# A change to a kernel

A Trainium2 kernel in raw Bass. Each change is traced through the code before it is run; then its result is given, and at the end why.

## The inputs

The reference program's inputs, by name, type and shape:

~~~text
x: float32 [4, 512, 512]
fside_BxSxS_0: float32 [4, 512, 512]
cond_512: float32 [4, 128]
L0_cond_w: float32 [512]
L0_cond_u: float32 [512]
L0_ffn_rms_weight: float32 [512]
L0_ffn_router_w: float32 [512, 8]
L0_ffn_w_gate: float32 [8, 512, 256]
L0_ffn_w_up: float32 [8, 512, 256]
L0_ffn_w_down: float32 [8, 256, 512]
L0_ffn_sw_gate: float32 [512, 256]
L0_ffn_sw_up: float32 [512, 256]
L0_ffn_sw_down: float32 [256, 512]
L1_cond_w: float32 [512]
L1_cond_u: float32 [512]
L1_ffn_gate_w: float32 [32, 512]
L1_ffn_w1: float32 [32, 512, 352]
L1_ffn_w2: float32 [32, 352, 512]
L1_ffn_w3: float32 [32, 512, 352]
L1_ffn_sw1: float32 [512, 704]
L1_ffn_sw2: float32 [704, 512]
L1_ffn_sw3: float32 [512, 704]
~~~

## The kernel

This version passes the check below. Parts that the changes do not touch are left out, as marked.

~~~python
from contextlib import ExitStack
import concourse.bass as bass
from concourse import mybir
P = 128
T = 2048
D = 512
NT = T // P
ROWS = T + 512
CAP = 512
F32 = mybir.dt.float32
F16 = mybir.dt.float16
I32 = mybir.dt.int32
U32 = mybir.dt.uint32
ALU = mybir.AluOpType
ACT = mybir.ActivationFunctionType
AX_X = mybir.AxisListType.X
XS = 8.0
WS = 64.0
UN = 1.0 / (XS * WS)
E30 = 10686474581524.463
EXPERTS = (8, 32)
TOPK = (2, 6)
INNER = (256, 352)
NKS = (2, 3)
NB0, NB1 = 39, 128
# ... lines 26 to 32 stand in the diff
    if n < S1:
        return "routed", 0, n - R0
    if n < R1:
        return "shared", 1, n - S1
    return "routed", 1, n - R1
def finished(n):
    what, l, j = kind(n)
# ... lines 40 to 42 left out
def xslot(n):
    what, l, j = kind(n)
    if l == 0:
        return n
    return S1 + j // 2 if what == "shared" else 71 + j
def pieces():
# ... lines 49 to 55 stand in the diff
            out.append((1, e, c * 1088, 1088, (m % SLOTS1) * 4352 + c * 1088, "pool" if pool else "dve"))
    return out
PIECES = pieces()
def place1(e):
    return ((e + 2 if e < 32 else e - 32) % SLOTS1) * 4352
def low_count(k):
# ... lines 62 to 75 stand in the diff
    yield "k_load", 0
    yield "k_load", 1
    yield "w_load", 0
# ... lines 79 to 83 left out
    def first_half(u, inner):
        yield "k_fwd", u
        if u + 1 < 32:
# ... lines 87 to 93 stand in the diff
        yield "k_max", u
# ... lines 95 to 100 stand in the diff
    half = [32]
    def after_unit(h):
# ... lines 103 to 107 left out
    def next_half(inner=()):
        h = half[0]
        if h >= 64:
            yield from inner
            return
        half[0] += 1
        if h % 2 == 0:
            yield from first_half(h // 2, inner)
        else:
# ... lines 117 to 128 stand in the diff
        def gates():
            for i in now:
                yield "gate", i
            for i in now:
# ... lines 133 to 203 stand in the diff
        for g in range(4):
            if s == 4 * g + 5:
                yield "r_top", 4 + g
# ... lines 207 to 216 stand in the diff
            yield "f_turn", f - 1
            yield "f_lo", f - 1
# ... lines 219 to 224 stand in the diff
                yield "h_turn", n - 1
            if 0 <= b < 32:
# ... lines 227 to 234 stand in the diff
                if h == 0 and s == 4 * g + 5:
                    yield "r_pos", 4 + g
# ... lines 237 to 247 stand in the diff
        yield "gather", R1 + j
    yield "turn", R1
# ... lines 250 to 265 left out
    yield "end", 0
def outputs():
    had, out = {}, []
# ... lines 269 to 277 stand in the diff
    with ExitStack() as ctx:
        ctx.enter_context(nc.allow_low_precision(reason="sums of at most 16 ones are exact in float16"))
        def sb(name, shape, dt=F32):
# ... lines 281 to 288 stand in the diff
        psG = [[ctx.enter_context(nc.psum_tensor(f"psG{a}{c}", [P, 512], F32)) for c in range(2)] for a in range(2)]
        psX = ctx.enter_context(nc.psum_tensor("psX", [P, 512], F32))
        psH = ctx.enter_context(nc.psum_tensor("psH", [P, 512], F32))
        psO = [ctx.enter_context(nc.psum_tensor(f"psO{a}", [P, 512], F32)) for a in range(2)]
        C = sb("C", [P, 528])
        ident, iota, U32f, dconst, tid = C[:, 0:128], C[:, 128:256], C[:, 256:384], C[:, 384:512], C[:, 512:528]
        iota16 = sb("iota16", [P, 128], F16)
# ... lines 296 to 309 left out
        K = [sb(f"wkK{i}", [P, 512]) for i in range(2)]
        EK = sb("wkEK", [P, 512])
        EU = [sb(f"wkEU{i}", [P, 512]) for i in range(2)]
        EKV = sb("wkEKV", [P, 512])
# ... lines 314 to 328 stand in the diff
        lg = sb("lg", [P, 4, 32])
        mx = sb("mx", [P, 4, 8])
        ix = sb("ix", [P, 4, 8], U32)
        ixf = sb("ixf", [P, 4, 8])
        ex = sb("ex", [P, 4, 32])
        et = sb("et", [P, 4, 8])
        s1 = sb("s1", [P, 4, 1])
        s2 = sb("s2", [P, 4, 1])
# ... lines 337 to 341 left out
        Wd = [sb(f"Wd{i}", [P, 4, 32]) for i in range(2)]
        posb = sb("posb", [P, 16 * 8])
        gq = sb("gq", [P, 32])
        gi = sb("gi", [P, 32], I32)
        gj = sb("gj", [P, 32])
        qa = sb("qa", [P, 32])
        ja = sb("ja", [P, 32])
        cn = sb("cn", [P, 4, 8])
# ... lines 350 to 356 stand in the diff
              [pair(W[:, 26112:27136]) for W in (Whi, Wlo)]]
        idt = OT[:, 0:128]
# ... lines 359 to 370 stand in the diff
        d_add = [sem(f"d_add{i}") for i in range(4)]
        s_zero, s_c16, s_cs0, s_cs1, s_dec, s_one, s_gain, s_exw, s_half, s_rms, s_rw = (sem(n) for n in (
            "s_zero", "s_c16", "s_cs0", "s_cs1", "s_dec", "s_one", "s_gain", "s_exw", "s_half", "s_rms", "s_rw"))
        (k_ekr, k_eu, k_min, k_ekv, k_fd, k_fn, k_gd, k_gn, k_sd, k_sn, k_den, k_euv, k_max, k_num, k_rec, k_out,
# ... lines 375 to 385 stand in the diff
            "b_turned", "b_wsl", "b_hi", "b_lo", "b_gu", "b_tanh", "b_sil", "b_h", "b_ht", "b_hshi", "b_hslo",
            "b_down", "b_outv", "b_outa"))
        V, A, G, S, M = nc.vector, nc.scalar, nc.gpsimd, nc.sync, nc.tensor
        def bc(ap, shape):
            return ap.to_broadcast(shape)
# ... lines 391 to 393 left out
        def tile(f):
            return divmod(f, NT)
        def low(k):
            who, count = low_count(k)
# ... lines 398 to 413 left out
        def bank(o):
            return 0 if S1 <= o < 71 else o % 2
        def shared_of(o):
# ... lines 417 to 426 stand in the diff
        l_bank = [psG[1][1], psX]
        def k_ready(f):
# ... lines 429 to 432 left out
        def _(eng):
            def setup(_):
                for dst, src in ((C[:, :], cst), (sv[:, :], svec), (cnd[:, :, :], cond),
                                 (rw[0][:, :, :], rout), (rw[1][:, :, :], gatew)):
                    S.dma_start(dst, src).then_inc(d_const, 16)
            def dummies(_):
# ... lines 439 to 445 stand in the diff
                if n >= 2:
                    eng.wait_ge(k_euv, n - 1)
                    eng.wait_ge(k_ekv, n - 1)
                S.dma_start(K[n % 2][:, :], fT[c * P:c * P + P, b * 512:b * 512 + 512]).then_inc(d_k[n % 2], 16)
            def k_store(bb):
                b = BATCHES[bb][1]
                eng.wait_ge(k_rt, 4 * bb + 4)
                S.dma_start(BASE[(b - 2) * 512:(b - 1) * 512, :].rearrange("(q p) c -> p q c", p=P),
                            RT[b % 2][:, :, :]).then_inc(d_base[b % 2], 16)
            def k_back(i):
                eng.wait_ge(f_gate, NT + i - 8 + 1)
# ... lines 457 to 489 stand in the diff
                l, e, c0, cw, at, who = PIECES[k]
                if k >= 2:
                    eng.wait_ge(*low(k - 2))
                S.dma_start(ST[k % 2][:, 0:cw], WD[l][e][:, c0:c0 + cw]).then_inc(d_w[k % 2], 16)
            def down(n):
                what, l, j = kind(n)
                o, first, last = finished(n)
                if what == "shared" and last:
# ... lines 498 to 509 stand in the diff
        @block.gpsimd
        def _(eng):
            def k_mul(n):
# ... lines 513 to 516 left out
                G.tensor_tensor(EKV[:, :], EK[:, :], K[n % 2][:, :], ALU.mult).then_inc(k_ekv, 1)
            def k_num_(n):
# ... lines 519 to 522 left out
            def f_var_(f):
# ... lines 524 to 527 left out
            def w_lo(k):
# ... lines 529 to 533 left out
            def gather(n):
                what, l, j = kind(n)
# ... lines 536 to 573 stand in the diff
        @block.scalar
        def _(eng):
            def setup(_):
                eng.wait_ge(s_cs0, 1)
                A.activation(cs[:, 1, 0:4], cs[:, 0, 0:4], ACT.Exp, scale=-1.0).then_inc(s_cs1, 1)
                eng.wait_ge(d_const, 5 * 16)
                A.activation(cs[:, 6, :], sv[:, 0:8], ACT.Exp).then_inc(s_exw, 1)
# ... lines 581 to 602 left out
            def k_turn(n):
# ... lines 604 to 606 left out
                if 2 <= bb < 6:
                    eng.wait_ge(f_gate, 4 * (bb - 1))
                if n == 20:
                    eng.wait_ge(r_tab, 8)
                if bb >= 6:
                    eng.wait_ge(d_base[b % 2], 16)
# ... lines 613 to 628 stand in the diff
                bx = f_bank[l]
                eng.wait_ge(f_turned, f + 1)
                if f >= 1:
                    eng.wait_ge(f_lgm, f)
                A.copy(HT32[:, :], bx[:, :]).then_inc(f_ht, 1)
# ... lines 634 to 643 left out
            def r_top(g):
                l, b = divmod(g, 4)
                E, K_ = EXPERTS[l], TOPK[l]
# ... lines 647 to 682 left out
            def h_turn(n):
# ... lines 684 to 687 left out
                A.copy(HS[a][:, 0, 0:w], psH[:, 0:w]).then_inc(b_hshi, 1)
            def down(n):
                what, l, j = kind(n)
                if what == "shared":
# ... lines 692 to 701 stand in the diff
            for what, n in stages():
                if what in mine:
                    mine[what](n)
        @block.vector
        def _(eng):
            links = [0]
            def after(op):
                links[0] += 1
                op.then_inc(v_link, 1)
                eng.wait_ge(v_link, links[0])
# ... lines 712 to 778 left out
            def k_out_(n):
# ... lines 780 to 783 left out
                V.scalar_tensor_tensor(out=f[:, :], in0=f[:, :], scalar=cs[:, 5, b:b + 1], in1=FD[n % 2][:, :], op0=ALU.mult,
                                       op1=ALU.mult).then_inc(k_out, 1)
            def gate(f):
                l, i = tile(f)
                b, q = divmod(i, 4)
                eng.wait_ge(f_tanh, f + 1)
# ... lines 790 to 798 stand in the diff
            def f_lo_(f):
                l, i = tile(f)
                z = f if l == 0 else S1 + i
                eng.wait_ge(f_hi, f + 1)
                V.scalar_tensor_tensor(out=XSp[z % 4][:, 1, :], in0=f_bank[l][:, :], scalar=XS,
                                       in1=XSp[z % 4][:, 0, :], op0=ALU.mult, op1=ALU.subtract).then_inc(f_lo, 1)
            def logit(f):
                l, i = tile(f)
                E = EXPERTS[l]
                eng.wait_ge(f_lgm, f + 1)
                V.tensor_copy(lg[:, i % 4, 0:E], l_bank[l][:, 0:E]).then_inc(f_lg, 1)
            def choices(l, b):
                E, K_ = EXPERTS[l], TOPK[l]
                o = OH[:, b * 64:b * 64 + 64] if l == 0 else OH[:, 0:4 * K_ * E]
                return tuple(a.rearrange("p (q k e) -> p q k e", q=4, k=K_) for a in (o, OT[:, 0:4 * K_ * E]))
            def r_top(g):
# ... lines 815 to 838 left out
            def r_wts(g):
                l, b = divmod(g, 4)
                E, K_ = EXPERTS[l], TOPK[l]
                o, ot = choices(l, b)
                eng.wait_ge(r_ex, g + 1)
# ... lines 844 to 847 left out
                eng.wait_ge(r_et, g + 1)
                after(V.tensor_tensor(et[:, :, 0:K_], et[:, :, 0:K_], bc(s1[:, :, :], [P, 4, K_]), ALU.mult))
# ... lines 850 to 872 stand in the diff
                ks = slice(0, 4 * K_)
                after(V.tensor_reduce(gq[:, ks].rearrange("p (q k) -> p q k", q=4), ot, AX_X, ALU.add))
# ... lines 875 to 886 left out
            def hots(l, h):
                NB, K_ = (NB0, NB1)[l], TOPK[l]
                A16, B16 = AB[l][h % 2][:, 0], AB[l][h % 2][:, 1]
                if h >= 2:
# ... lines 891 to 900 stand in the diff
            def hot(h):
                hots(1, h)
            def rows(l, src, work):
                after(V.scalar_tensor_tensor(out=work, in0=src, scalar=0.0, in1=dconst[:, 0:src.shape[1]],
                                             op0=ALU.is_equal, op1=ALU.mult))
                V.scalar_tensor_tensor(out=idx[l][:, :], in0=src, scalar=-1.0, in1=work, op0=ALU.add,
                                       op1=ALU.add).then_inc(r_idx, 1)
            def table0(_):
# ... lines 909 to 919 left out
                eng.wait_ge(r_posr, 4)
# ... lines 921 to 923 left out
                after(V.tensor_reduce(gq[:, ks].rearrange("p (i k) -> p i k", i=16), ov, AX_X, ALU.add))
                split_slot(ks)
# ... lines 926 to 938 stand in the diff
                eng.wait_ge(r_tab, 8 + 24)
                rows(1, psO[1][:, 0:NB1], idt)
            def w_lo(k):
# ... lines 942 to 955 left out
            def turn(n):
# ... lines 957 to 971 stand in the diff
                                       op0=ALU.mult, op1=ALU.subtract).then_inc(b_lo, 1)
# ... lines 973 to 982 left out
            def h_turn(n):
# ... lines 984 to 986 left out
            def down(n):
                what, l, j = kind(n)
                o, first, last = finished(n)
# ... lines 990 to 1000 stand in the diff
                if what in mine:
                    mine[what](n)
        @block.tensor
        def _(eng):
            columns = {}
            seen = dict(logit=0, pos=0)
            def k_turn(n):
# ... lines 1008 to 1023 left out
            def f_turn(f):
                l, i = tile(f)
                bx = f_bank[l]
                if l == 0:
                    eng.wait_ge(f_norm, f + 1)
                else:
                    eng.wait_ge(f_gate, f + 1)
                    eng.wait_ge(b_lo, NB0)
                    logits_free()
# ... lines 1033 to 1039 stand in the diff
                E = EXPERTS[l]
                eng.wait_ge(f_ht, f + 1)
                if l == 1:
                    eng.wait_ge(f_lo, f + 1)
# ... lines 1044 to 1051 left out
            def r_pos_(g):
                l, b = divmod(g, 4)
                E = EXPERTS[l]
# ... lines 1055 to 1067 left out
                op.then_inc(r_pos, 1)
                seen["pos"] += 1
            def hots(l, h, out):
                A16, B16 = AB[l][h % 2][:, 0], AB[l][h % 2][:, 1]
                n, last = out.shape[1], (7, 23)[l]
                eng.wait_ge(r_hot, 8 * l + h + 1)
                for r in range(4):
# ... lines 1075 to 1081 stand in the diff
            def table0(_):
                logits_free()
                M.matmul(l_bank[0][:, 0:8], ones16[:, :], macc[4][:, 0:8], start=True, stop=True).then_inc(r_cnt, 1)
                eng.wait_ge(r_cni, 1)
                for h in range(8):
                    hots(0, h, l_bank[0][:, 0:NB0])
            def turn(n):
# ... lines 1089 to 1138 left out
            def h_turn(n):
# ... lines 1140 to 1146 left out
            def down(n):
# ... lines 1148 to 1150 left out
                eng.wait_ge(b_hslo, n + 1)
                if first:
# ... lines 1153 to 1159 stand in the diff
                off0 = 8 * INNER[l]
                for q in range(NK):
                    for x, half_ in ((0, Whi), (0, Wlo), (1, Whi)):
                        op = M.matmul(psO[bank(o)][:, :], HS[a][:, x, q * P:q * P + P],
                                      columns[n](half_, off0 + q * 512, 512),
# ... lines 1165 to 1172 stand in the diff
def kernel(**inputs):
# ... lines 1174 to 1210 left out
    for name, a in (("x", x), ("fT", fT), ("cst", cst), ("svec", svec), ("cond", cond),
                    ("rout", rout), ("gatew", gatew), ("W0", W0), ("W1", W1)):
        arrays[name] = a
        args.append(nc.dram_tensor(name, list(a.shape), mybir.dt.from_np(a.dtype), kind="ExternalInput").ap())
# ... lines 1215 to 1218 left out
~~~

## The check

Each version is built for the chip and then run in the instruction-level simulator with its race detector on. The run must end, and the outputs must be finite and agree with the reference within bounds. A version can fail by a data race, a semaphore race, a deadlock, NaN or inf, wrong values, a read of memory that it has not written, or a refusal by the build. The simulator fills memory that was never written with NaN and refuses most reads of bytes that still belong to an earlier tile.

## Change 1, to the kernel above

~~~diff
--- before.py
+++ after.py
@@ -26,7 +26,7 @@
 SLOTS1 = 6
 R0, S1, R1, NBLK = 16, 55, 87, 215
 BATCHES = ((0, 0), (0, 1), (0, 2), (0, 3), (1, 2), (1, 3), (1, 0), (1, 1))
-KX = 18
+KX = 16
 def kind(n):
     if n < R0:
         return "shared", 0, n
@@ -49,7 +49,7 @@
     out = []
     for e in (8, 0, 1, 2, 3, 4, 5, 6, 7):
         for c in range(3):
-            out.append((0, e, c * 1024, 1024, e * 3072 + c * 1024, "dve" if e == 8 else "pool"))
+            out.append((0, e, c * 1024, 1024, e * 3072 + c * 1024, "pool" if 3 <= len(out) < 14 else "dve"))
     for m, e in enumerate([32, 33] + list(range(32))):
         for c in range(4):
             pool = c % 2 == 1 if m < 2 else m < SLOTS1
@@ -62,14 +62,15 @@
     who = PIECES[k][5]
     return who, sum(p[5] == who for p in PIECES[:k + 1])
 def gate_step(i):
-    return i + 5 if i < 12 else 17 + (i - 12) // 2
+    return min(i + 5, 17)
 def stages():
     k = [0]
-    def weights(n, upto):
+    def weights(n, upto, later=False):
         while n > 0 and k[0] < upto:
             yield "w_load", k[0] + 1
             yield "w_hi", k[0]
-            yield "w_lo", k[0]
+            if not later:
+                yield "w_lo", k[0]
             k[0] += 1
             n -= 1
     yield "setup", 0
@@ -87,7 +88,7 @@
             yield "k_exp", u + 1
         yield from inner
         yield "k_bwd", u
-    def second_half(u):
+    def second_half(u, piece=None):
         yield "k_den", u
         if u + 1 < 32:
             yield "k_min", u + 1
@@ -95,6 +96,8 @@
         yield "k_num", u
         if u + 1 < 32:
             yield "k_mul", u + 1
+        if piece is not None:
+            yield "w_lo", piece
         if u + 2 < 32:
             yield "k_load", u + 2
         yield "k_rec", u
@@ -117,12 +120,12 @@
             yield from second_half(h // 2)
             yield from inner
             yield from after_unit(h)
-    for s in range(25):
+    for s in range(19):
         now = [i for i in range(NT) if gate_step(i) == s]
         turned = [i for i in range(NT) if gate_step(i) + 1 == s]
         b = s - 7
-        for g in range(4):
-            if s == gate_step(4 * g + 3) + 2:
+        for g in range(3):
+            if s == 4 * g + 10:
                 yield "r_top", g
         for i in turned:
             yield "f_scale", i
@@ -133,71 +136,84 @@
                 yield "f_sq", i
         if s < 16:
             yield from first_half(s, gates())
-        elif 17 <= s < 20:
-            yield from next_half(gates())
         else:
+            if s == 16:
+                yield "k_turn", 15
             yield from gates()
-        if 1 <= s <= 16:
+        if 1 <= s < 16:
             yield "k_turn", s - 1
         for i in turned:
             yield "row", i
-        for i in range(NT):
-            if max(gate_step(i) - 2, gate_step(i - 4) + 1 if i >= 4 else 0) == s and i >= 3:
+        for i in range(3, NT):
+            if min(i + 2, 15) == s:
                 yield "x_load", i
         for i in range(NT):
-            if max(gate_step(i) - 1, gate_step(i - 4) + 1 if i >= 4 else 0) == s:
+            if min(i + 4, 16) == s:
                 yield "f_tanh", i
         if s < 16:
-            yield from second_half(s)
-        if 0 <= b < NT:
+            yield from second_half(s, s - 2 if 5 <= s else None)
+        if b >= 0:
             yield "gu_pe", b
         for i in turned:
             yield "f_turn", i
             yield "f_lo", i
             yield "logit", i
-        if 0 <= b < NT:
+        if b >= 0:
             yield "gu", b
-        if 0 <= b - 1 < NT:
+        if b >= 1:
             yield "x2_load", b - 1
             yield "h_turn", b - 1
         for i in now:
             yield "f_var", i
         if s < 16:
             yield "k_out", s
-        if 0 <= b - 2 < NT:
+        if b >= 2:
             yield "down", b - 2
-        for g in range(4):
-            if s == gate_step(4 * g + 3) + 2:
+        for g in range(3):
+            if s == 4 * g + 10:
                 yield "r_pos", g
                 yield "r_wts", g
-        yield from weights(1 if s < 12 else 2, 27)
+        if s < 3:
+            yield from weights(1, 27)
+        elif 4 <= s < 15:
+            yield from weights(1, 27, later=True)
+        elif s >= 15:
+            yield from weights(2, 27)
         if s == 2:
             yield "dummies", 0
-        if s == 20:
-            yield "table0", 0
+    yield "r_top", 3
+    yield "gu_pe", 12
+    yield "r_pos", 3
+    yield "r_wts", 3
+    yield "table0", 0
     for j in range(3):
         yield "gather", R0 + j
-    yield from next_half()
-    yield "turn", R0
-    for j in range(NB0 + 2):
+    for j in range(-4, NB0 + 2):
         n = R0 + j
-        if n + 3 < S1:
+        if n >= R0 and n + 3 < S1:
             yield "gather", n + 3
-        if n + 1 < S1:
+        if R0 <= n + 1 < S1:
             yield "turn", n + 1
-        if n < S1:
+        if 12 < n < S1:
             yield "gu_pe", n
-        if j * 28 // 38 != (j - 1) * 28 // 38 or j >= 38:
+        if n < R0:
+            yield from weights(2, 27)
+        if j >= -2 and ((j + 2) * 32 // 42 != (j + 1) * 32 // 42 or j >= 39):
             yield from next_half()
         if n < S1:
             yield "gu", n
-        if 0 <= j - 1 < NB0:
+        if n - 1 < R0:
+            yield "x2_load", n - 1
+        if n - 1 < S1:
             yield "h_turn", n - 1
-        if 0 <= j - 2 < NB0:
+        if n - 2 < S1:
             yield "down", n - 2
-    for i in range(3):
-        yield "x_load", NT + i
+        if j >= 37:
+            yield "y_load", j - 37
+    for i in range(2):
+        yield "pick", i
     yield from weights(4, 51)
+    yield "x_sum", 0
     yield "f_tanh", NT
     for s in range(NT + 3):
         f = NT + s
@@ -207,10 +223,13 @@
         if s < NT:
             yield "gate", f
             yield "row", f
-        if s + 3 < NT:
-            yield "x_load", f + 3
         if s + 1 < NT:
+            yield "x_sum", s + 1
             yield "f_tanh", f + 1
+        if s + 2 < NT:
+            yield "pick", s + 2
+        if 4 <= s + 2 < NT:
+            yield "y_load", s + 2
         if s < 8:
             yield "k_back", s + 8
         if 1 <= s <= NT:
@@ -219,6 +238,7 @@
         for h in (0, 1):
             b = 2 * (s - 2) + h
             n = S1 + b
+            slot = 2 * s + h
             if 0 <= b < 32:
                 yield "gu_pe", n
             if 0 <= b - 1 < 32:
@@ -227,8 +247,9 @@
                 yield "gu", n
             if h == 0 and 1 <= s <= NT:
                 yield "logit", f - 1
-            if h == 0 and b >= 0 and b // 2 < NT:
-                yield "x2_load", S1 + b // 2
+            for g in range(3):
+                if 0 <= slot - 1 - 2 * (4 * g + 6) < 6:
+                    yield "hot_pe", 6 * g + slot - 1 - 2 * (4 * g + 6)
             if 0 <= b - 2 < 32:
                 yield "down", n - 2
             for g in range(4):
@@ -237,11 +258,12 @@
                     yield "r_wts", 4 + g
                 if h == 1 and s == 4 * g + 5:
                     yield "r_slot", g
-                if g < 3 and 4 * g + 6 <= s <= 4 * g + 8:
-                    yield "hot", 6 * g + 2 * (s - 4 * g - 6) + h
+                if g < 3 and 0 <= slot - 2 * (4 * g + 6) < 6:
+                    yield "hot", 6 * g + slot - 2 * (4 * g + 6)
                 if g == 3 and h == 1 and s == 18:
                     for q in range(6):
                         yield "hot", 18 + q
+                        yield "hot_pe", 18 + q
         yield from weights(2 if s < 4 else 1, 51)
     yield "table1", 0
     for j in range(3):
@@ -269,9 +291,9 @@
     for n in range(NBLK):
         o, _, last = finished(n)
         if last:
-            what = kind(n)[0]
-            had[what, o % 4] = had.get((what, o % 4), 0) + 1
-            out.append((what, had[what, o % 4]))
+            how = "add" if n >= R1 else "store"
+            had[how, o % 4] = had.get((how, o % 4), 0) + 1
+            out.append((how, had[how, o % 4]))
     return out
 OUT = outputs()
 def build(nc, xtok, fT, cst, svec, cond, rout, gatew, W0, W1, Y1):
@@ -281,8 +303,9 @@
             return ctx.enter_context(nc.sbuf_tensor(name, shape, dt))
         def sem(name):
             return ctx.enter_context(nc.semaphore(name))
-        X = [nc.dram_tensor(f"xrows{l}", [ROWS, D + EXPERTS[l]], F32, kind="Internal").ap() for l in range(2)]
-        Y0 = nc.dram_tensor("y0rows", [ROWS, D], F32, kind="Internal").ap()
+        X = [nc.dram_tensor(f"xrows{l}", [ROWS, D + 32 * l], F32, kind="Internal").ap() for l in range(2)]
+        SL = nc.dram_tensor("slots0", [NB0 * P, D], F32, kind="Internal").ap()
+        Y0 = nc.dram_tensor("y0rows", [T, D], F32, kind="Internal").ap()
         BASE = nc.dram_tensor("base1", [1024, D], F32, kind="Internal").ap()
         Y = [Y0, Y1]
         WD = [W0, W1]
@@ -314,15 +337,16 @@
         FD = [sb(f"wkFD{i}", [P, 512]) for i in range(2)]
         FN = [sb(f"wkFN{i}", [P, 512]) for i in range(2)]
         RT = [sb(f"RT{i}", [P, 4, 512]) for i in range(2)]
-        XR = [sb(f"XR{i}", [P, 512]) for i in range(4)]
         HT32 = sb("HT32", [P, 512])
         cnd = HT32[:, :].rearrange("p (b k) -> p b k", b=4)
         sm = sb("sm", [P, NT, 4])
         XSp = [sb(f"XSp{i}", [P, 2, 512], F16) for i in range(4)]
         XG = [sb(f"XG{i}", [P, D + 32]) for i in range(3)]
         zero, squares = XG[0], XG[2]
+        XR = [sb(f"XR{i}", [P, 512])[:, :] for i in range(4)] + [XG[i][:, 0:512] for i in range(2)]
+        X1 = [K[0], K[1], EU[0], EU[1], EK, EKV]
+        PK = [[FD[0], FN[0]], [FD[1], FN[1]]]
         WSL = sb("WSL", [P, 8])
-        jnk = sb("jnk", [P, 8])
         H32 = [sb(f"H32{i}", [P, 384]) for i in range(2)]
         HS = [sb(f"HS{i}", [P, 2, 384], F16) for i in range(2)]
         OB = [sb(f"OB{i}", [P, 512]) for i in range(4)]
@@ -350,7 +374,9 @@
         cni = sb("cni", [P, 8], I32)
         ebf = sb("ebf", [P, 39])
         ebi = sb("ebi", [P, 39], I32)
-        ohB = sb("ohB", [P, 39, 8], F16)
+        le = sb("le", [P, 39, 8], F16)
+        wk0 = sb("wk0", [P, NT, 2])
+        sl0 = sb("sl0", [P, 2 * NT], U32)
         def pair(ap):
             return ap.rearrange("p (a r n) -> p a r n", a=2, r=4)
         AB = [[pair(RT[1][:, i, :].bitcast(F16)) for i in range(2)],
@@ -359,12 +385,14 @@
         idx = [sb("idx0", [P, 39], U32), posb[:, :].bitcast(U32)]
         d_const, d_zero = sem("d_const"), sem("d_zero")
         d_k = [sem(f"d_k{i}") for i in range(2)]
-        d_x = [sem(f"d_x{i}") for i in range(4)]
+        d_x = [sem(f"d_x{i}") for i in range(6)]
+        d_y = [sem(f"d_y{i}") for i in range(6)]
+        d_pick = [sem(f"d_pick{i}") for i in range(2)]
         d_x2 = [sem(f"d_x2{i}") for i in range(4)]
         d_w = [sem(f"d_w{i}") for i in range(2)]
         d_g = [sem(f"d_g{i}") for i in range(3)]
-        d_row = [[sem(f"d_row{l}{i}") for i in range(4)] for l in range(2)]
-        d_gatew = [[sem(f"d_gatew{l}{i}") for i in range(2)] for l in range(2)]
+        d_row = [sem(f"d_row{i}") for i in range(6)]
+        d_gatew = [sem(f"d_gatew{i}") for i in range(2)]
         d_base = [sem(f"d_base{i}") for i in range(2)]
         d_back = [sem(f"d_back{i}") for i in range(8)]
         d_store = [sem(f"d_store{i}") for i in range(4)]
@@ -375,11 +403,11 @@
          k_turned, k_rt) = (sem(n) for n in (
              "k_ekr", "k_eu", "k_min", "k_ekv", "k_fd", "k_fn", "k_gd", "k_gn", "k_sd", "k_sn", "k_den", "k_euv",
              "k_max", "k_num", "k_rec", "k_out", "k_turned", "k_rt"))
-        f_tanh, f_gate, f_sq, f_var, f_pow, f_norm, f_turned, f_ht, f_hi, f_lo, f_lgm, f_lg = (sem(n) for n in (
-            "f_tanh", "f_gate", "f_sq", "f_var", "f_pow", "f_norm", "f_turned", "f_ht", "f_hi", "f_lo", "f_lgm", "f_lg"))
-        r_sub, r_ex, r_et, r_mask, r_wd, r_red, r_pos, r_posr, r_hot, r_tab, r_idx, r_cnt, r_cni, r_exp = (
+        f_part, f_x1, f_tanh, f_gate, f_sq, f_var, f_pow, f_norm, f_turned, f_ht, f_hi, f_lo, f_lgm, f_lg = (sem(n) for n in (
+            "f_part", "f_x1", "f_tanh", "f_gate", "f_sq", "f_var", "f_pow", "f_norm", "f_turned", "f_ht", "f_hi", "f_lo", "f_lgm", "f_lg"))
+        r_sub, r_ex, r_et, r_mask, r_wd, r_red, r_pos, r_posr, r_hot, r_tab, r_idx, r_cnt, r_cni, r_exp, r_wk, r_sl = (
             sem(n) for n in ("r_sub", "r_ex", "r_et", "r_mask", "r_wd", "r_red", "r_pos", "r_posr", "r_hot", "r_tab",
-                             "r_idx", "r_cnt", "r_cni", "r_exp"))
+                             "r_idx", "r_cnt", "r_cni", "r_exp", "r_wk", "r_sl"))
         v_link = sem("v_link")
         w_scl, w_hi, w_lov, w_lop = (sem(n) for n in ("w_scl", "w_hi", "w_lov", "w_lop"))
         b_turned, b_wsl, b_hi, b_lo, b_gu, b_tanh, b_sil, b_h, b_ht, b_hshi, b_hslo, b_down, b_outv, b_outa = (sem(n) for n in (
@@ -417,10 +445,11 @@
             return o + 1 if o < R0 else o - S1 + 17
         def routed_of(o):
             return o - R0 + 1 if o < S1 else o - 71 + NB0 + 1
-        def freed(eng, o):
-            if o >= 4:
-                before, count = OUT[o - 4]
-                eng.wait_ge((d_store if before == "shared" else d_add)[o % 4], 16 * count)
+        def landed(eng, o):
+            how, count = OUT[o]
+            eng.wait_ge((d_store if how == "store" else d_add)[o % 4], 16 * count)
+        def rows_stored(f):
+            return f // 6 + 1
         def k_bank(n):
             return psX if n < KX else psG[0][1]
         f_bank = [psG[0][1], psX]
@@ -439,7 +468,7 @@
                 eng.wait_ge(s_zero, 1)
                 for k in range(4):
                     rows = slice(T + P * k, T + P * k + P)
-                    for dst, w in ((X[0], D + 8), (X[1], D + 32), (Y[0], D), (Y[1], D)):
+                    for dst, w in ((X[0], D), (X[1], D + 32), (Y1, D)):
                         S.dma_start(dst[rows, :], zero[:, 0:w]).then_inc(d_zero, 16)
             def k_load(n):
                 l, b, c = unit(n)
@@ -457,33 +486,38 @@
                 eng.wait_ge(k_rt, 32)
                 S.dma_start(RT[i // 4 % 2][:, i % 4, :], BASE[(i - 8) * P:(i - 7) * P, :]).then_inc(d_back[i - 8], 16)
             def x_load(f):
-                l, i = tile(f)
-                if f >= 4:
-                    eng.wait_ge(f_turned, f - 3)
-                    lb, ib = tile(f - 4)
-                    eng.wait_ge(d_row[lb][f % 4], 16 * (ib // 4 + 1))
-                if l == 1 and i == 0:
-                    eng.wait_ge(d_add[(S1 - 1) % 4], 16 * OUT[S1 - 1][1])
-                src = (xtok if l == 0 else Y0)[i * P:i * P + P, :]
-                S.dma_start(XR[f % 4][:, :], src).then_inc(d_x[f % 4], 16)
+                if f >= 6:
+                    eng.wait_ge(f_turned, f - 5)
+                    eng.wait_ge(d_row[f % 6], 16 * (f // 6))
+                if f == 4:
+                    eng.wait_ge(d_zero, 16 * 12)
+                S.dma_start(XR[f % 6], xtok[f * P:f * P + P, :]).then_inc(d_x[f % 6], 16)
+            def y_load(i):
+                if i == 0:
+                    eng.wait_ge(k_rt, 32)
+                    for o in range(12, 16):
+                        landed(eng, o)
+                if i >= 6:
+                    eng.wait_ge(b_outv, shared_of(S1 + i - 6))
+                S.dma_start(X1[i % 6][:, :], Y0[i * P:i * P + P, :]).then_inc(d_y[i % 6], 16)
             def x2_load(o):
-                l, i = (0, o) if o < R0 else (1, o - S1)
-                freed(eng, o)
-                src = (xtok if l == 0 else Y0)[i * P:i * P + P, :]
-                S.dma_start(OB[o % 4][:, :], src).then_inc(d_x2[o % 4], 16)
+                if o >= 4:
+                    landed(eng, o - 4)
+                S.dma_start(OB[o % 4][:, :], xtok[o * P:o * P + P, :]).then_inc(d_x2[o % 4], 16)
             def row(f):
                 l, i = tile(f)
                 if l == 0:
                     eng.wait_ge(f_norm, f + 1)
                 else:
                     eng.wait_ge(f_gate, f + 1)
-                S.dma_start(X[l][i * P:i * P + P, 0:D], XR[f % 4][:, :]).then_inc(d_row[l][f % 4], 16)
+                S.dma_start(X[l][i * P:i * P + P, 0:D], XR[f % 6]).then_inc(d_row[f % 6], 16)
             def r_wts(g):
-                l, b = divmod(g, 4)
-                E = EXPERTS[l]
-                eng.wait_ge(r_wd, g + 1)
-                S.dma_start(X[l][b * 512:b * 512 + 512, D:D + E].rearrange("(q p) e -> p q e", p=P),
-                            Wd[b % 2][:, :, 0:E]).then_inc(d_gatew[l][b % 2], 16)
+                b = g - 4
+                if b < 0:
+                    return
+                eng.wait_ge(r_wd, b + 1)
+                S.dma_start(X[1][b * 512:b * 512 + 512, D:D + 32].rearrange("(q p) e -> p q e", p=P),
+                            Wd[b % 2][:, :, :]).then_inc(d_gatew[b % 2], 16)
             def w_load(k):
                 if k == len(PIECES):
                     return
@@ -498,12 +532,15 @@
                     i = j if l == 0 else j // 2
                     eng.wait_ge(b_outv, shared_of(o))
                     S.dma_start(Y[l][i * P:i * P + P, :], OB[o % 4][:, :]).then_inc(d_store[o % 4], 16)
+                if what == "routed" and l == 0:
+                    eng.wait_ge(b_outa, routed_of(o))
+                    S.dma_start(SL[j * P:j * P + P, :], OB[o % 4][:, :]).then_inc(d_store[o % 4], 16)
             def end(_):
                 for k in range(4):
-                    eng.wait_ge(d_add[k], 16 * max(c for o, (w, c) in enumerate(OUT) if w == "routed" and o % 4 == k))
-                    eng.wait_ge(d_store[k], 16 * max(c for o, (w, c) in enumerate(OUT) if w == "shared" and o % 4 == k))
+                    eng.wait_ge(d_add[k], 16 * max(c for o, (w, c) in enumerate(OUT) if w == "add" and o % 4 == k))
+                    eng.wait_ge(d_store[k], 16 * max(c for o, (w, c) in enumerate(OUT) if w == "store" and o % 4 == k))
             mine = dict(setup=setup, dummies=dummies, k_load=k_load, k_store=k_store, k_back=k_back, x_load=x_load,
-                        x2_load=x2_load, row=row, r_wts=r_wts, w_load=w_load, down=down, end=end)
+                        y_load=y_load, x2_load=x2_load, row=row, r_wts=r_wts, w_load=w_load, down=down, end=end)
             for what, n in stages():
                 if what in mine:
                     mine[what](n)
@@ -536,38 +573,51 @@
                 g = n - R0 if l == 0 else NB0 + j
                 if j == 0:
                     eng.wait_ge(r_idx, l + 1)
-                    eng.wait_ge(d_zero, 16 * 16)
-                    for o in range(4):
-                        eng.wait_ge(d_row[l][o], 16 * 4)
-                    for o in range(2):
-                        eng.wait_ge(d_gatew[l][o], 16 * 2)
-                if g == 2:
+                    eng.wait_ge(d_zero, 16 * 12)
+                    for f in range(NT * l + 10, NT * l + 16):
+                        eng.wait_ge(d_row[f % 6], 16 * rows_stored(f))
+                    if l == 1:
+                        for o in range(2):
+                            eng.wait_ge(d_gatew[o], 16 * 2)
+                if g < 3:
+                    eng.wait_ge(f_turned, NT)
                     eng.wait_ge(f_sq, NT)
+                if NB0 <= g < NB0 + 3:
+                    eng.wait_ge(f_turned, 2 * NT)
                 if g >= 3:
                     eng.wait_ge(b_turned, g - 2)
-                    eng.wait_ge(b_wsl, g - 2)
-                w = D + EXPERTS[l]
+                if g >= NB0 + 3:
+                    eng.wait_ge(b_wsl, g - NB0 - 2)
+                w = D + 32 * l
                 G.indirect_dma_start(
                     out=XG[g % 3][:, 0:w], out_offset=None, in_=X[l][:, :],
                     in_offset=bass.IndirectOffsetOnAxis(ap=idx[l][:, j:j + 1], axis=0)).then_inc(d_g[g % 3], 16)
             def down(n):
                 what, l, j = kind(n)
-                if what == "shared":
+                if what == "shared" or l == 0:
                     return
                 o, first, last = finished(n)
                 eng.wait_ge(b_outa, routed_of(o))
-                if j == 0:
+                if j % 4 == 0:
                     for p in range(o - 4, o):
-                        eng.wait_ge(d_store[p % 4], 16 * OUT[p][1])
-                elif l == 0:
-                    eng.wait_ge(d_add[(o - 1) % 4], 16 * OUT[o - 1][1])
-                elif j % 4 == 0:
-                    for p in range(o - 4, o):
-                        eng.wait_ge(d_add[p % 4], 16 * OUT[p][1])
+                        landed(eng, p)
                 G.indirect_dma_start(
-                    out=Y[l][:, :], out_offset=bass.IndirectOffsetOnAxis(ap=idx[l][:, j:j + 1], axis=0),
+                    out=Y1[:, :], out_offset=bass.IndirectOffsetOnAxis(ap=idx[1][:, j:j + 1], axis=0),
                     in_=OB[o % 4][:, :], in_offset=None, compute_op=ALU.add).then_inc(d_add[o % 4], 16)
-            mine = dict(k_mul=k_mul, k_num=k_num_, f_var=f_var_, w_lo=w_lo, gather=gather, down=down)
+            def pick(i):
+                if i == 0:
+                    eng.wait_ge(r_sl, 1)
+                    eng.wait_ge(k_rt, 32)
+                    for o in range(S1 - 4, S1):
+                        landed(eng, o)
+                if i >= 2:
+                    eng.wait_ge(f_x1, i - 1)
+                for k in range(2):
+                    G.indirect_dma_start(
+                        out=PK[i % 2][k][:, :], out_offset=None, in_=SL[:, :],
+                        in_offset=bass.IndirectOffsetOnAxis(ap=sl0[:, 2 * i + k:2 * i + k + 1], axis=0)
+                    ).then_inc(d_pick[i % 2], 16)
+            mine = dict(k_mul=k_mul, k_num=k_num_, f_var=f_var_, w_lo=w_lo, gather=gather, pick=pick, down=down)
             for what, n in stages():
                 if what in mine:
                     mine[what](n)
@@ -613,16 +663,25 @@
                 A.copy(RT[b % 2][:, :, c * P:c * P + P],
                        k_bank(n)[:, :].rearrange("p (q c) -> p q c", q=4)).then_inc(k_rt, 1)
             def f_tanh_(f):
-                eng.wait_ge(d_x[f % 4], 16 * (f // 4 + 1))
-                A.activation(XR[f % 4][:, :], XR[f % 4][:, :], ACT.Tanh, scale=0.5).then_inc(f_tanh, 1)
+                if f < NT:
+                    eng.wait_ge(d_x[f % 6], 16 * (f // 6 + 1))
+                    src = XR[f % 6]
+                else:
+                    eng.wait_ge(f_x1, f - NT + 1)
+                    eng.wait_ge(f_turned, f - 5)
+                    eng.wait_ge(d_row[f % 6], 16 * rows_stored(f - 6))
+                    src = X1[(f - NT) % 6][:, :]
+                    if f % 6 in (4, 5):
+                        eng.wait_ge(b_turned, NB0)
+                A.activation(XR[f % 6], src, ACT.Tanh, scale=0.5).then_inc(f_tanh, 1)
             def f_sq_(f):
                 eng.wait_ge(f_gate, f + 1)
                 if f >= 1:
                     eng.wait_ge(f_sq, f)
-                A.activation(squares[:, 0:512], XR[f % 4][:, :], ACT.Square, accum_out=sm[:, f, 0:1]).then_inc(f_sq, 1)
+                A.activation(squares[:, 0:512], XR[f % 6], ACT.Square, accum_out=sm[:, f, 0:1]).then_inc(f_sq, 1)
             def f_scale(f):
                 eng.wait_ge(f_pow, f + 1)
-                A.activation(XR[f % 4][:, :], XR[f % 4][:, :], ACT.Copy, scale=sm[:, f, 2:3]).then_inc(f_norm, 1)
+                A.activation(XR[f % 6], XR[f % 6], ACT.Copy, scale=sm[:, f, 2:3]).then_inc(f_norm, 1)
             def f_turn(f):
                 l, i = tile(f)
                 z = f if l == 0 else S1 + i
@@ -692,10 +751,12 @@
                     return
                 o, first, last = finished(n)
                 eng.wait_ge(b_down, n + 1)
-                eng.wait_ge(b_wsl, routed_of(o))
-                freed(eng, o)
-                A.activation(OB[o % 4][:, :], psO[bank(o)][:, :], ACT.Copy,
-                             scale=WSL[:, n % 8:n % 8 + 1]).then_inc(b_outa, 1)
+                landed(eng, o - 4)
+                scale = UN
+                if l == 1:
+                    eng.wait_ge(b_wsl, j + 1)
+                    scale = WSL[:, n % 8:n % 8 + 1]
+                A.activation(OB[o % 4][:, :], psO[bank(o)][:, :], ACT.Copy, scale=scale).then_inc(b_outa, 1)
             mine = dict(setup=setup, k_exp=k_exp, k_fwd=k_fwd, k_turn=k_turn, f_tanh=f_tanh_, f_sq=f_sq_,
                         f_scale=f_scale, f_turn=f_turn, r_top=r_top, w_hi=w_hi_, turn=turn, gu=gu, h_turn=h_turn,
                         down=down)
@@ -790,9 +851,20 @@
                 eng.wait_ge(k_rt, k_ready(f))
                 if l == 1 and i >= 8:
                     eng.wait_ge(d_back[i - 8], 16)
-                x = XR[f % 4]
-                V.scalar_tensor_tensor(out=x[:, :], in0=x[:, :], scalar=1.0, in1=RT[b % 2][:, q, :],
+                x = XR[f % 6]
+                V.scalar_tensor_tensor(out=x, in0=x, scalar=1.0, in1=RT[b % 2][:, q, :],
                                        op0=ALU.add, op1=ALU.mult).then_inc(f_gate, 1)
+            def x_sum(i):
+                x = X1[i % 6]
+                eng.wait_ge(d_y[i % 6], 16 * (i // 6 + 1))
+                eng.wait_ge(d_pick[i % 2], 32 * (i // 2 + 1))
+                for k in range(2):
+                    op = V.scalar_tensor_tensor(out=x[:, :], in0=PK[i % 2][k][:, :], scalar=wk0[:, i, k:k + 1],
+                                                in1=x[:, :], op0=ALU.mult, op1=ALU.add)
+                    if k == 0:
+                        op.then_inc(f_part, 1)
+                        eng.wait_ge(f_part, i + 1)
+                op.then_inc(f_x1, 1)
             def f_var_(f):
                 eng.wait_ge(f_sq, f + 1)
                 V.tensor_scalar(sm[:, f, 1:2], sm[:, f, 0:1], 1.0 / D, 1e-6, ALU.mult, ALU.add).then_inc(f_var, 1)
@@ -850,23 +922,21 @@
                 if l == 0:
                     after(V.tensor_reduce(s2[:, :, :], et[:, :, 0:K_], AX_X, ALU.add))
                     after(V.reciprocal(s2[:, :, :], s2[:, :, :]))
-                    after(V.tensor_scalar(s2[:, :, :], s2[:, :, :], UN, None, ALU.mult))
-                    after(V.tensor_tensor(et[:, :, 0:K_], et[:, :, 0:K_], bc(s2[:, :, :], [P, 4, K_]), ALU.mult))
+                    V.tensor_tensor(wk0[:, 4 * b:4 * b + 4, :], et[:, :, 0:2], bc(s2[:, :, :], [P, 4, 2]),
+                                    ALU.mult).then_inc(r_wk, 1)
+                    eng.wait_ge(r_pos, g + 1)
+                    V.tensor_copy(posb[:, b * 32:b * 32 + 32], l_bank[0][:, 0:32]).then_inc(r_posr, 1)
+                    return
                 after(V.tensor_tensor(ot, o, bc(et[:, :, 0:K_].unsqueeze(3), [P, 4, K_, E]), ALU.mult))
                 if b >= 2:
-                    eng.wait_ge(d_gatew[l][b % 2], 16)
-                elif l == 1:
-                    eng.wait_ge(d_gatew[0][b % 2], 32)
+                    eng.wait_ge(d_gatew[b % 2], 16)
                 V.tensor_reduce(Wd[b % 2][:, :, 0:E], ot.rearrange("p q k e -> p q e k"), AX_X,
                                 ALU.add).then_inc(r_wd, 1)
-                if l == 0:
-                    eng.wait_ge(r_pos, g + 1)
-                    V.tensor_copy(posb[:, b * 32:b * 32 + 32], l_bank[0][:, 0:32]).then_inc(r_posr, 1)
             def r_slot(b):
                 K_, E = TOPK[1], EXPERTS[1]
                 o, ot = choices(1, b)
                 eng.wait_ge(r_pos, 4 + b + 1)
-                eng.wait_ge(r_wd, 4 + b + 1)
+                eng.wait_ge(r_wd, b + 1)
                 V.tensor_tensor(ot, o, bc(l_bank[1][:, 0:4 * E].rearrange("p (q e) -> p q e", q=4).unsqueeze(2),
                                           [P, 4, K_, E]), ALU.mult).then_inc(r_posr, 1)
                 eng.wait_ge(r_posr, 4 + b + 1)
@@ -891,10 +961,11 @@
                     eng.wait_ge(r_tab, 8 * l + h - 1)
                 elif l == 1:
                     eng.wait_ge(b_down, S1)
+                n0 = 4 * h % (32 if l == 0 else 24)
+                V.tensor_tensor(A16, bc(iota16[:, :].unsqueeze(1), [P, 4, P]),
+                                bc(qa[:, n0:n0 + 4].unsqueeze(2), [P, 4, P]), ALU.is_equal)
                 for r in range(4):
-                    i = (4 * h + r) // K_
-                    n = (4 * h + r) % (32 if l == 0 else 24)
-                    V.tensor_scalar(A16[:, r, :], iota16[:, :], qa[:, n:n + 1], None, ALU.is_equal)
+                    i, n = (4 * h + r) // K_, n0 + r
                     op = V.tensor_scalar(B16[:, r, 0:NB], iota16[:, 0:NB], ja[:, n:n + 1], tid[:, i:i + 1],
                                          ALU.is_equal, ALU.mult)
                 op.then_inc(r_hot, 1)
@@ -926,13 +997,12 @@
                 after(V.tensor_copy(ja[:, ks], gj[:, ks]))
                 for h in range(8):
                     hots(0, h)
-                after(V.tensor_tensor(ohB[:, :, :], bc(cn[:, 1:2, :], [P, 39, 8]),
+                after(V.tensor_tensor(le[:, :, :], bc(cn[:, 1:2, :], [P, 39, 8]),
                                       bc(iota[:, 0:39].unsqueeze(2), [P, 39, 8]), ALU.is_le))
-                after(V.tensor_reduce(ebf[:, :].unsqueeze(2), ohB[:, :, :], AX_X, ALU.add))
+                after(V.tensor_reduce(ebf[:, :].unsqueeze(2), le[:, :, :], AX_X, ALU.add))
                 after(V.tensor_scalar(ebf[:, :], ebf[:, :], 7.0, None, ALU.min))
-                after(V.tensor_copy(ebi[:, :], ebf[:, :]))
-                V.tensor_tensor(ohB[:, :, :], bc(iota[:, 0:8].unsqueeze(1), [P, 39, 8]),
-                                bc(ebf[:, :].unsqueeze(2), [P, 39, 8]), ALU.is_equal).then_inc(r_exp, 1)
+                V.tensor_copy(ebi[:, :], ebf[:, :]).then_inc(r_exp, 1)
+                V.tensor_copy(sl0[:, :], gq[:, :]).then_inc(r_sl, 1)
                 eng.wait_ge(r_tab, 8)
                 rows(0, psl[:, 0:NB0], idt[:, 0:NB0])
             def table1(_):
@@ -957,15 +1027,11 @@
                 what, l, j = kind(n)
                 z, g = xslot(n), (n - R0 if l == 0 else NB0 + j)
                 w = WSL[:, n % 8:n % 8 + 1]
-                eng.wait_ge(d_g[g % 3], 16 * (g // 3 + 1))
-                if g >= 8:
-                    eng.wait_ge(b_outa, g - 7)
-                if l == 0:
-                    eng.wait_ge(b_wsl, g) if g else eng.wait_ge(r_exp, 1)
-                    V.tensor_tensor_reduce(jnk[:, :], XG[g % 3][:, D:D + 8], ohB[:, j, :], 1.0, 0.0, ALU.mult, ALU.add,
-                                           w).then_inc(b_wsl, 1)
-                else:
+                if l == 1:
                     e = j // 4
+                    eng.wait_ge(d_g[g % 3], 16 * (g // 3 + 1))
+                    if j >= 8:
+                        eng.wait_ge(b_outa, g - 7)
                     V.tensor_copy(w, XG[g % 3][:, D + e:D + e + 1]).then_inc(b_wsl, 1)
                 eng.wait_ge(b_hi, g + 1)
                 V.scalar_tensor_tensor(out=XSp[z % 4][:, 1, :], in0=psX[:, :], scalar=XS, in1=XSp[z % 4][:, 0, :],
@@ -990,11 +1056,16 @@
                 if what == "routed" or not last:
                     return
                 eng.wait_ge(b_down, n + 1)
-                eng.wait_ge(d_x2[o % 4], 16 * OUT[o][1])
-                V.scalar_tensor_tensor(out=OB[o % 4][:, :], in0=psO[bank(o)][:, :], scalar=UN, in1=OB[o % 4][:, :],
+                if l == 0:
+                    eng.wait_ge(d_x2[o % 4], 16 * OUT[o][1])
+                    before = OB[o % 4]
+                else:
+                    landed(eng, o - 4)
+                    before = X1[j // 2 % 6]
+                V.scalar_tensor_tensor(out=OB[o % 4][:, :], in0=psO[bank(o)][:, :], scalar=UN, in1=before[:, :],
                                        op0=ALU.mult, op1=ALU.add).then_inc(b_outv, 1)
             mine = dict(setup=setup, k_min=k_min_, k_fwd=k_fwd, k_bwd=k_bwd, k_den=k_den_, k_max=k_max_, k_rec=k_rec_,
-                        k_out=k_out_, gate=gate, f_var=f_var_, f_lo=f_lo_, logit=logit, r_top=r_top, r_wts=r_wts,
+                        k_out=k_out_, x_sum=x_sum, gate=gate, f_var=f_var_, f_lo=f_lo_, logit=logit, r_top=r_top, r_wts=r_wts,
                         r_slot=r_slot, hot=hot, table0=table0, table1=table1, w_lo=w_lo, turn=turn, gu=gu,
                         h_turn=h_turn, down=down)
             for what, n in stages():
@@ -1033,7 +1104,7 @@
                 if f >= 1:
                     eng.wait_ge(f_lo, f)
                 for q in range(4):
-                    op = M.transpose(bx[:, q * P:q * P + P], XR[f % 4][:, q * P:q * P + P], ident)
+                    op = M.transpose(bx[:, q * P:q * P + P], XR[f % 6][:, q * P:q * P + P], ident)
                 op.then_inc(f_turned, 1)
             def logit(f):
                 l, i = tile(f)
@@ -1075,7 +1146,7 @@
                     op = M.matmul(out, A16[:, r, :], B16[:, r, 0:n], start=(h == 0 and r == 0),
                                   stop=(h == last and r == 3))
                 op.then_inc(r_tab, 1)
-            def hot(h):
+            def hot_pe(h):
                 if h == 0:
                     eng.wait_ge(b_outa, NB0)
                 hots(1, h, psO[1][:, 0:NB1])
@@ -1153,7 +1224,7 @@
                     before = o - 1 if S1 < o < 71 or o == S1 else o - 2
                     if o == 71:
                         eng.wait_ge(r_idx, 2)
-                    elif before >= 0 and OUT[before][0] == "shared":
+                    elif before >= 0 and (before < R0 or S1 <= before < 71):
                         eng.wait_ge(b_outv, shared_of(before))
                     elif before >= 0:
                         eng.wait_ge(b_outa, routed_of(before))
@@ -1165,8 +1236,8 @@
                                       start=(q == 0 and x == 0 and half_ is Whi and first),
                                       stop=(q == NK - 1 and x == 1 and last))
                 op.then_inc(b_down, 1)
-            mine = dict(k_turn=k_turn, f_turn=f_turn, logit=logit, r_pos=r_pos_, hot=hot, table0=table0, turn=turn,
-                        gu_pe=gu_pe, h_turn=h_turn, down=down)
+            mine = dict(k_turn=k_turn, f_turn=f_turn, logit=logit, r_pos=r_pos_, hot_pe=hot_pe, table0=table0,
+                        turn=turn, gu_pe=gu_pe, h_turn=h_turn, down=down)
             for what, n in stages():
                 if what in mine:
                     mine[what](n)
~~~

### Trace

1. Hunks in order.
- Schedule constants: KX 18→16; layer-0 pieces 3 to 13 on Pool, the others on DVE; `gate_step` becomes min(i+5, 17).
- Stages: `weights` gains a deferred low half. First loop is 19 steps, then the routed loop starts at j=-4. `y_load`, `pick`, `x_sum` and `hot_pe` are new.
- `OUT` counts store or add. Layer-0 routed blocks are stored to DRAM `SL`; X[0] loses its gate columns, Y0 its padding.
- XR has 6 slots, two of them XG[0] and XG[1]. X1 aliases six k buffers, PK four more.
- `le` replaces `ohB`; `wk0` and `sl0` are new. Semaphores d_y, d_pick, f_part, f_x1, r_wk and r_sl are new; d_row and d_gatew are reshaped.
- Gather, down, turn, r_wts, hots, table0 and bank waits change accordingly.

2. XR on XG[0]. `zero` is XG[0]; `x_load(4)` waits `d_zero, 16 * 12`, and the dummies are 4 × 3 = 12 DMAs. They are issued at s=2, x_load(4) at s=6. For f=6 the waits are f_turned 1 and d_row[0] ≥ 16. For f=15 they are f_turned 10 and d_row[3] ≥ 32, which are the turn and row of tile 9. Row 9 is emitted at s=15 before x_load(15), and f_turn(9) sits on PE at s=15 and needs nothing later from Sync. There is no cycle there.

3. XG back to gathers. `g < 3` waits f_turned 16 and f_sq 16. The j==0 loop covers rows 10 to 15, with counts 2,2,3,3,3,3. For tile 16, tanh writes XG[0] after `b_turned, NB0`, f_turned 11 and d_row[4] ≥ 32. Layer-1 gathers wait f_turned 32 and rows 26 to 31 (counts 5,5,5,5,6,6), including tiles 28 and 29 in the aliased slots. Each reuse has its line.

4. Does a gate column of XG still get read in layer 0? `turn` on DVE now touches XG only under `if l == 1`. There b_wsl counts j+1, and gather g waits g-NB0-2, which is block g-3. WSL slot n%8 is reused after `b_outa, g - 7`. The counts agree.

5. Step-18 burst. Tiles 12 to 15 are gated at 17 and turned at 18. XSp slot 3 for tile 15 needs gu_pe(11), which PE issues earlier in step 18. gu_pe(12) follows the loop, and the j loop skips n=12 through `if 12 < n`. At j=-4 the sequence is gu 12, x2_load 11, h_turn 11, down 10, after 11, 10, 10, 9 at step 18. No block is lost or doubled.

6. Weights. Steps 0 to 2 handle pieces 0 to 2. Steps 4 to 14 do the high half of 3 to 13, whose low halves come at steps 5 to 15 by `s - 2`. Piece 14's high half comes at step 15. Steps 15 to 18 take 14 to 21, and j=-4 to -2 take 22 to 26. Could a PE wait on the last piece miss Pool's work, now that piece 26 is DVE's? `w_load(15)` waits `low(13)`, and pieces chain through the two ST buffers, so finishing 26 implies Pool's 3 to 13. How PE itself waits is left out, but a wait on DVE's counter for piece 26 is safe through this chain.

7. `y_load(0)` blocks Sync at j=37 on `k_rt, 32`. Halves are taken from j=-2: 30 by j=37, the 31st at j=38, the 32nd at j=39. Do those need Sync? Unit 31 has no k_load, since u+2 < 32 fails. ACT's down at j=39 is block 37, waiting for the store of block 33, issued at j=35; at j=40 block 38 needs block 34, issued at j=36. Only bases b=2,3 are stored, from earlier units. `after_unit` is left out; nothing printed makes unit 31 depend on Sync's work behind `y_load(0)`. No deadlock is shown.

8. Do the aliased k buffers still have readers? y_load(0) and pick(0) both wait k_rt 32, after all units have been used. X1 reuse: y_load(6) at s=4 waits b_outv of output S1, whose down is at s=3, h=1. That output depends on tanh(16), so ACT's read is covered too. PK reuse waits `f_x1, i - 1`, i.e. x_sum(i-2).

9. `x_sum`: the first op increments f_part and DVE waits i+1 before the dependent second op. The Trainium skill's vector page says the DRAIN does not make a same-engine read-after-write safe, so this wait is needed and present. d_pick reaches 32 per tile, and two tiles of one parity never overlap. wk0 has no direct wait on r_wk. Its write is followed by the posb copy with r_posr, which table0 waits on the same engine; that queue is strict FIFO.

10. SL and order. The Trainium skill's DMA page states that issuing on one queue does not order DMAs, and only the full count proves landing. pick(0) calls landed for 51 to 54, each earlier store having been awaited before its OB slot was rewritten (`landed(eng, o - 4)`). y_load(0) does the same for 12 to 15. Store 16 cannot fill the count for 12, because ACT waits for 12 first.

11. Values. Layer-0 blocks get UN in ACT; wk0 is et over its sum. sl0 copies gq, laid out `(i k)`, matching column 2i+k. Slot = block × 128 + partition requires gq to be zero-based; split_slot is left out, and the one-hot table on qa and ja is consistent with that. SL has 4992 rows for 39 blocks. Pad slots read the zeroed X[0] rows.

12. r_wd now counts only layer 1: Sync and r_slot wait b+1, b = 0..3. Left-out lines could wait on it, but none is printed. d_gatew reaches 32 for each parity, and b ≥ 2 waits 16. Both agree.

13. Hots. A16 is [P,4,128] fp16; iota16 broadcast and qa[:, n0:n0+4] broadcast fit, with n0 at most 28 or 20. It is a two-input SBUF op, legal on DVE. hot(h) sits at slot 8g+12+q, hot_pe one slot later. hot(h) waits for hot_pe(h-2), already issued. Group 3 pairs them at slot 37. psO[1] is free, since layer-1 shared blocks use bank 0.

14. PSUM. k_turn(16) moves to psG[0][1]. Unit 16's second half comes at j=0, after gu_pe(15), which needs the last f_lo. turn(R0) on psX comes at j=-1 after k_turn 15. The exact PE waits are left out; KX is the named boundary, and it moved with the schedule.

15. Down waits. For o=16, before=14 gives b_outv; for o=55, 54 gives b_outa; for 72, 70 gives b_outv. Space grows by roughly 200 bytes a partition, and semaphores by about ten.

16. No printed fault remains. The riskiest access is tanh of tile 16 into XG[0], closed by `eng.wait_ge(b_turned, NB0)`; next is y_load into the k buffers, closed by `eng.wait_ge(k_rt, 32)`. The residual risk lies in left-out waits on KX and r_wd. The forecast is a pass.

Verdict before the run: it passes the check (chance of passing: 79 in 100).

### Result

The version passed the check. It also gave the right result on a Trainium2 chip.

## Why change 1 passed

A near version deadlocked:

~~~text
DeadlockException: Deadlock detected!
simulate(): machine quiescent with 14 timeline(s) still parked — deadlock:
  Core 0: SP waits for DVE, DVE waits for ACT, ACT waits for SP.
  Core 0: SP is stuck at I-467 (DMACopy, kernel.py:502): b_outv (Sem229) is 16 and must be >= 17. DVE I-8245 (TensorScalarPtr, kernel.py:1065) would add 1, but comes 9 instructions after I-8228, where DVE is stuck; 15 more instructions would add to it.
  Core 0: DVE is stuck at I-8228 (TensorScalarPtr, kernel.py:875): f_hi (Sem192) is 18 and must be >= 19. ACT I-4110 (Activation, kernel.py:695) would add 1, but com
~~~

From that version to this one:

~~~diff
--- before.py
+++ after.py
@@ -229,6 +229,6 @@
         if s + 2 < NT:
             yield "pick", s + 2
-        if s + 4 < NT:
-            yield "y_load", s + 4
+        if 4 <= s + 2 < NT:
+            yield "y_load", s + 2
         if s < 8:
             yield "k_back", s + 8
~~~

The tight place is reuse of the six `X1` slots. In `y_load`, `if i >= 6: eng.wait_ge(b_outv, shared_of(S1 + i - 6))` makes Sync wait for the shared output that last read the slot. For i=6 the value is 17. DVE's `down` that supplies it handles the second block of output `S1`, emitted at s=3, h=1.

The passing schedule has `if 4 <= s + 2 < NT: yield "y_load", s + 2`, so `y_load(6)` stands at s=4. In general output i-6 finishes at s=i-3 and `y_load(i)` stands at s=i-2, one step later.

The near version emitted `y_load(s + 4)`, so `y_load(6)` stood at s=2. The message shows SP at `b_outv` 16, needing 17, and DVE needing `f_hi` 19, which is `f_lo(18)` at s=3, ahead of that `down`. ACT had not reached `f_turn(18)`. The message cuts off ACT's wait; likely it is `w_hi` at the end of s=2, whose data comes from a `w_load` behind the blocked `y_load`. The deciding rule comes from code and message: an in-order queue must not wait on work that needs something later in that same queue.

The trace in hindsight. The forecast was right. Step 8 decided it: "y_load(6) at s=4 waits b_outv of output S1, whose down is at s=3, h=1" recounts correctly, though only i=6 was tried; the one-step margin holds up to i=15 at s=13. Steps 6, 7, 12 and 14 rested partly on left-out lines (PE's weight waits, `after_unit`, `r_wd` readers, PE waits around `KX`), and step 11 on `split_slot`. The simulator pass settles those doubts for that check; the reported correct chip result supports the values there but does not prove every ordering.

To carry over. When a prefetch on an in-order queue is moved earlier and waits for its buffer to be freed, compare the step of the freeing instruction with the prefetch's step, and check what later work on that queue the freeing chain needs.
